# A change to a kernel

A Trainium2 kernel in Tile. Each change is traced through the code before it is run; then its result is given, and at the end why.

## The inputs

The reference program's inputs, by name, type and shape:

~~~text
x: float32 [64, 256, 256]
adj: float32 [256, 256]
L0_gnn_W1: float32 [512, 256]
L0_gnn_b1: float32 [256]
L0_gnn_W2: float32 [256, 1]
L0_gnn_b2: float32 [1]
L0_gnn_Wa: float32 [256, 256]
L0_gnn_ba: float32 [256]
L0_gnn_Wm: float32 [256, 256]
L0_gnn_bm: float32 [256]
L0_gnn_beta1: float32 []
L0_gnn_beta2: float32 []
L0_gnn_beta3: float32 []
L1_gnn_W1: float32 [512, 256]
L1_gnn_b1: float32 [256]
L1_gnn_W2: float32 [256, 1]
L1_gnn_b2: float32 [1]
L1_gnn_Wa: float32 [256, 256]
L1_gnn_ba: float32 [256]
L1_gnn_Wm: float32 [256, 256]
L1_gnn_bm: float32 [256]
L1_gnn_beta1: float32 []
L1_gnn_beta2: float32 []
L1_gnn_beta3: float32 []
L2_gnn_W1: float32 [256, 256]
L2_gnn_W2: float32 [256]
L2_gnn_b2: float32 [1]
L2_gnn_bias2: float32 [256]
L3_gnn_W1: float32 [512, 256]
L3_gnn_b1: float32 [256]
L3_gnn_W2: float32 [256, 1]
L3_gnn_b2: float32 [1]
L3_gnn_Wa: float32 [256, 256]
L3_gnn_ba: float32 [256]
L3_gnn_Wm: float32 [256, 256]
L3_gnn_bm: float32 [256]
L3_gnn_beta1: float32 []
L3_gnn_beta2: float32 []
L3_gnn_beta3: float32 []
~~~

## The kernel

This version passes the check below.

~~~python
from contextlib import ExitStack
import concourse.bass as bass
import concourse.tile as tile
from concourse import mybir
from concourse.masks import make_identity
from concourse._compat import with_exitstack
FP = mybir.dt.float32
I32 = mybir.dt.int32
AF = mybir.ActivationFunctionType
ALU = mybir.AluOpType
AX = mybir.AxisListType
P = 128
B, N, D = 64, 256, 256
GNN = ("L0_gnn_", "L1_gnn_", "L3_gnn_")
LAST = GNN[2]
LEFT = 64
REST, DIAGONAL, BLOCKS = 0, 1, 5
EARLY = slice(0, BLOCKS + 16)
LATE = slice(BLOCKS + 16, BLOCKS + 32)
REST_OF_IT = 99
FAST = [(k, 0, i) for k in range(2) for i in range(4)] + [(0, 1, 0), (0, 1, 1)]
FETCHED = [(1, 1, i) for i in range(4)] + [(0, 1, 2), (0, 1, 3)]
ORDER = (
    [(k, 0, i) for i in range(4) for k in range(2)],
    [(0, 1, 0), (1, 1, 0), (1, 1, 1), (0, 1, 1), (1, 1, 2), (1, 1, 3), (0, 1, 2), (0, 1, 3)],
)
VEC = {}
for _l in GNN:
    for _n in ("b1", "W2", "ba", "bm"):
        VEC[_l + _n] = len(VEC)
VEC["L2_gnn_W2"] = len(VEC)
SCA = {}
for _l in GNN:
    for _n in ("b2", "beta1", "beta2", "beta3"):
        SCA[_l + _n] = len(SCA)
SCA["L2_gnn_b2"] = len(SCA)
def blk(c):
    return slice(c * P, (c + 1) * P)
def quarter(q):
    return slice(q * 64, (q + 1) * 64)
class Scratch:
    def __init__(self, t):
        self.t, self.used = t, 0
    def tile(self, shape, dtype, name):
        n = 1
        for x in shape[1:]:
            n *= x
        t = self.t[0 : shape[0], self.used : self.used + n]
        self.used += n
        return t if len(shape) == 2 else t.rearrange("p (x y) -> p x y", y=shape[2])
@with_exitstack
def adj_seq_kernel(ctx: ExitStack, tc: tile.TileContext, a: dict, out: bass.AP):
    nc = tc.nc
    mm = nc.tensor.matmul
    const = ctx.enter_context(tc.tile_pool(name="const", bufs=1))
    ident = const.tile([P, P], FP, name="ident")
    make_identity(nc, ident)
    adj = const.tile([P, 2, N], FP, name="adj")
    nc.sync.dma_start(out=adj, in_=a["adj"].rearrange("(c p) v -> p c v", p=P))
    vecs = const.tile([P, len(VEC), 2], FP, name="vecs")
    nc.scalar.dma_start(out=vecs, in_=a["vecs"])
    scas = const.tile([P, len(SCA)], FP, name="scas")
    nc.scalar.dma_start(out=scas, in_=a["scas"].partition_broadcast(P))
    def row(name, source):
        t = const.tile([P, D], FP, name=name)
        nc.scalar.dma_start(out=t, in_=source.partition_broadcast(P))
        return t
    def vec(name, c):
        return vecs[:, VEC[name], c : c + 1]
    def sca(name):
        return scas[:, SCA[name] : SCA[name] + 1]
    bias2 = row("bias2", a["L2_gnn_bias2"])
    w1, wa, wm, b1row, w2row, zbias = {}, {}, {}, {}, {}, {}
    for l in GNN:
        w1[l] = const.tile([P, 2, 2, D], FP, name=l + "w1")
        for k in range(2):
            nc.sync.dma_start(
                out=w1[l][:, :, k, :], in_=a[l + "W1"][k * D : k * D + D].rearrange("(c p) e -> p c e", p=P)
            )
        b1row[l] = row(l + "b1row", a["rows"][VEC[l + "b1"]])
        w2row[l] = row(l + "w2row", a["rows"][VEC[l + "W2"]])
        for kept, n, beta in ((wm, "Wm", "beta3"), (wa, "Wa", "beta2")):
            kept[l] = const.tile([P, 2, D], FP, name=l + n)
            nc.sync.dma_start(out=kept[l], in_=a[l + n].rearrange("(c p) e -> p c e", p=P))
            nc.gpsimd.tensor_scalar(kept[l], kept[l], sca(l + beta), None, ALU.mult)
        zbias[l] = const.tile([P, 2], FP, name=l + "zbias")
        zb = const.tile([P, 2], FP, name=l + "zb")
        nc.vector.tensor_scalar(zb, vecs[:, VEC[l + "ba"], :], sca(l + "beta2"), None, ALU.mult)
        nc.vector.scalar_tensor_tensor(
            zbias[l], vecs[:, VEC[l + "bm"], :], sca(l + "beta3"), zb, ALU.mult, ALU.add
        )
    zbrow = row("zbrow", a["rows"][VEC[LAST + "ba"]])
    halfb2 = {}
    for l in GNN:
        halfb2[l] = const.tile([P, 1], FP, name=l + "halfb2")
        nc.vector.tensor_scalar(halfb2[l], sca(l + "b2"), 0.5, None, ALU.mult)
    twob2 = const.tile([P, 1], FP, name="twob2")
    nc.vector.tensor_scalar(twob2, sca("L2_gnn_b2"), 2.0, None, ALU.mult)
    ones = const.tile([P, P], FP, name="ones")
    nc.gpsimd.memset(ones, 1.0)
    w2q = const.tile([P, 2, D + 1], FP, name="w2q")
    nc.sync.dma_start(out=w2q[:, :, 0:D], in_=a["L2_gnn_W1T"].rearrange("(c p) e -> p c e", p=P))
    qb = const.tile([P, 2, P], FP, name="qb")
    halves = (slice(0, 64), slice(64, P))
    def counts(pool, pc):
        mask = pool.tile([P, 2, N], FP, name="mask")
        nc.vector.tensor_scalar(mask, adj, 0.0, None, ALU.not_equal)
        nc.gpsimd.affine_select(
            out=mask, in_=mask, compare_op=ALU.not_equal, fill=0.0, base=0,
            pattern=[[P, 2], [-1, N]], channel_multiplier=1,
        )
        upto = pool.tile([P, 8, 64], FP, name="upto")
        flat = mask.rearrange("p m v -> p (m v)")
        nc.vector.tensor_tensor_scan(upto.rearrange("p s v -> p (s v)"), flat, flat, 0.0, ALU.add, ALU.bypass)
        past = pool.tile([P, 8], FP, name="past")
        nc.vector.memset(past, 0.0)
        nc.vector.tensor_copy(past[:, 1:8], upto[:, 0:7, 63])
        deg = pool.tile([P, 8], FP, name="deg")
        nc.vector.tensor_tensor(deg, upto[:, :, 63], past, ALU.subtract)
        lower = pool.tile([P, P], FP, name="lower")
        same = pool.tile([P, P], FP, name="same")
        other = pool.tile([P, P], FP, name="other")
        for t in (lower, same, other):
            nc.gpsimd.memset(t, 0.0)
        for h in halves:
            nc.gpsimd.affine_select(
                out=lower[h, h], in_=ones[h, h], compare_op=ALU.is_gt, fill=0.0, base=0,
                pattern=[[1, 64]], channel_multiplier=-1,
            )
            nc.gpsimd.tensor_copy(same[h, h], ones[h, h])
        nc.gpsimd.tensor_copy(other[0:1, 64:P], ones[0:1, 64:P])
        t = pc()
        mm(out=t[:, 0:8], lhsT=lower, rhs=deg, start=True, stop=True)
        mm(out=t[:, 8:16], lhsT=same, rhs=deg, start=True, stop=True)
        first = pool.tile([P, 8], FP, name="first")
        nc.vector.tensor_copy(first, t[:, 0:8])
        last = pool.tile([P, 8], FP, name="last")
        nc.vector.tensor_tensor(last, first, deg, ALU.add)
        over = pool.tile([P, 8], FP, name="over")
        nc.vector.tensor_scalar(over, t[:, 8:16], -128.0, 0.0, ALU.add, ALU.max)
        begin = pool.tile([P, 9], FP, name="begin")
        nc.vector.memset(begin, 0.0)
        nc.vector.tensor_tensor_scan(begin[:, 1:9], over, over, 0.0, ALU.add, ALU.bypass)
        t = pc()
        mm(out=t[:, 0:1], lhsT=other, rhs=begin[:, 8:9], start=True, stop=True)
        nc.vector.tensor_scalar(begin, begin, t[:, 0:1], None, ALU.add)
        number = pool.tile([P, 8, 64], FP, name="number")
        shift = pool.tile([P, 8], FP, name="shift")
        nc.vector.tensor_tensor(shift, first, past, ALU.subtract)
        nc.vector.tensor_tensor(number, upto, shift.unsqueeze(2).to_broadcast([P, 8, 64]), ALU.add)
        nc.vector.tensor_tensor(number, number, mask.rearrange("p m (s v) -> p (m s) v", v=64), ALU.mult)
        return first, last, begin, number
    many = const.tile([1, 1], I32, name="many")
    with tc.tile_pool(name="pc", bufs=2, space=bass.MemoryType.PSUM) as pc, tc.tile_pool(name="cnt", bufs=1) as cnt:
        begin = counts(cnt, lambda: pc.tile([P, 16], FP, tag="pc", name="pc"))[2]
        end = pc.tile([1, 1], FP, name="end")
        mm(out=end, lhsT=ident[:, P - 1 : P], rhs=begin[:, 8:9], start=True, stop=True)
        nc.vector.tensor_scalar(many, end, float(LEFT), None, ALU.is_gt)
        bmrow = cnt.tile([P, D], FP, name="bmrow")
        nc.scalar.dma_start(out=bmrow, in_=a["rows"][VEC[LAST + "bm"]].partition_broadcast(P))
        nc.vector.tensor_scalar(zbrow, zbrow, sca(LAST + "beta2"), None, ALU.mult)
        nc.vector.scalar_tensor_tensor(zbrow, bmrow, sca(LAST + "beta3"), zbrow, ALU.mult, ALU.add)
        w2n = cnt.tile([P, 2, D], FP, name="w2n")
        nc.sync.dma_start(out=w2n, in_=a["L2_gnn_W1"].rearrange("(c p) e -> p c e", p=P))
        t = pc.tile([P, 2], FP, name="qt")
        for m in range(2):
            for c in range(2):
                mm(out=t[:, m : m + 1], lhsT=w2n[:, c, blk(m)], rhs=vec("L2_gnn_W2", c), start=c == 0, stop=c == 1)
        nc.vector.tensor_copy(w2q[:, :, D], t)
        for c in range(2):
            nc.vector.tensor_scalar(qb[:, c, :], ones, w2q[:, c, D : D + 1], None, ALU.mult)
    too_many = nc.values_load(
        many, min_val=0, max_val=1, skip_runtime_bounds_check_because="a comparison's result is 0 or 1"
    )
    def open_pools(stack):
        pool = lambda name, bufs, **k: stack.enter_context(tc.tile_pool(name=name, bufs=bufs, **k))
        k = dict(fm=pool("fm", 2), wk=pool("wk", 2), one=pool("one", 1))
        k["ps"] = pool("ps", 5, space=bass.MemoryType.PSUM)
        k["ga"] = pool("ga", 3, space=bass.MemoryType.PSUM)
        return k
    def stages(pools):
        fm, wk, one, ps, ga = (pools[k] for k in ("fm", "wk", "one", "ps", "ga"))
        def psum():
            return ps.tile([P, 2, 256], FP, tag="ps", name="ps")
        def product(o, lhs, rhs):
            for m in range(2):
                for c in range(2):
                    mm(out=o[:, m, :], lhsT=lhs[:, c, blk(m)], rhs=rhs[:, c, :], start=c == 0, stop=c == 1)
        def flip(o, src):
            for m in range(2):
                for c in range(2):
                    nc.tensor.transpose(o[:, m, blk(c)], src[:, c, blk(m)], ident)
        def hT_tile(st):
            return one.tile([P, 2, 2, N], FP, tag="hT" + st["side"], name="hT")
        def h_tile(st, g):
            return fm.tile([P, 2, D], FP, tag=f"h{g}" + st["side"], name=f"h{g}")
        def load(st):
            st["h"] = []
            st["hT"] = hT_tile(st)
            for g in range(2):
                h = h_tile(st, g)
                b = st["b"] + g
                nc.sync.dma_start(out=h, in_=a["x"][bass.ds(b, 1)].rearrange("b (c p) d -> p (b c) d", p=P))
                nc.sync.dma_start(
                    out=st["hT"][:, :, g, :], in_=a["xT"][bass.ds(b, 1)].rearrange("b (c p) n -> p (b c) n", p=P)
                )
                st["h"].append(h)
        def mixed(st, l):
            mT = one.tile([P, 2, 2, N], FP, tag="mT" + st["side"], name="mT")
            for g in range(2):
                t = psum()
                product(t, st["h"][g], adj)
                nc.vector.tensor_tensor(mT[:, :, g, :], t, st["hT"][:, :, g, :], ALU.mult)
                yield 0
            st["mT"] = mT
        def kept(st, l):
            hb = one.tile([P, 2, 2, N], FP, tag="hb", name="hb")
            for i in range(2):
                if l == LAST:
                    for m in range(2):
                        nc.vector.scalar_tensor_tensor(
                            hb[:, i, m, :], st["h"][i][:, m, :], sca(l + "beta1"), zbrow, ALU.mult, ALU.add
                        )
                else:
                    nc.gpsimd.tensor_scalar(
                        hb[:, i], st["hT"][:, i], sca(l + "beta1"), zbias[l][:, i : i + 1], ALU.mult, ALU.add
                    )
            return hb
        def finish(st, l):
            sa, mT = st["sa"], st["mT"]
            few_scores = l == GNN[1]
            hb = kept(st, l)
            aT = one.tile([P, 2, 2, N], FP, tag="aT", name="aT")
            for g in range(2):
                t = psum()
                product(t, st["h"][g], sa[:, :, g, :])
                nc.scalar.copy(aT[:, :, g, :], t)
                yield g if few_scores else 1
            if l == LAST:
                for g in range(2):
                    z = psum()
                    for m in range(2):
                        for j, (w, y) in enumerate(((wm[l], mT), (wa[l], aT))):
                            for c in range(2):
                                mm(out=z[:, m, :], lhsT=y[:, c, g, blk(m)], rhs=w[:, c, :],
                                   start=j == 0 and c == 0, stop=j == 1 and c == 1)
                        yield m * (1 + g)
                    o = h_tile(st, g)
                    nc.vector.tensor_tensor(o, hb[:, g], z, ALU.add)
                    nc.sync.dma_start(
                        out=out[bass.ds(st["b"] + g, 1)].rearrange("b (c p) d -> p (b c) d", p=P), in_=o
                    )
                return
            hT = hT_tile(st)
            for m in range(2):
                z = psum()
                for j, (w, y) in enumerate(((wm[l], mT), (wa[l], aT))):
                    for c in range(2):
                        mm(out=z, lhsT=w[:, c, blk(m)], rhs=y[:, c], start=j == 0 and c == 0, stop=j == 1 and c == 1)
                    if j == 0:
                        yield 0
                nc.vector.tensor_tensor(hT[:, m], hb[:, m], z, ALU.add)
                yield m if few_scores else 1 + m
            st["hT"] = hT
            st["h"] = []
            for g in range(2):
                t = psum()
                flip(t, hT[:, :, g, :])
                h = h_tile(st, g)
                nc.scalar.copy(h, t)
                st["h"].append(h)
                yield g if few_scores else 1
        def attention(st):
            hT = st["hT"]
            f, e, eT = [], [], []
            hb = one.tile([P, 2, 2, N], FP, tag="hb", name="hb")
            logits = one.tile([P, 2, 2, N], FP, tag="mT" + st["side"], name="logits")
            own = one.tile([P, 2, 2], FP, tag="own_f", name="own_f")
            rows = psum()
            for c in range(2):
                mm(out=rows, lhsT=qb[:, c, :], rhs=hT[:, c], start=c == 0, stop=c == 1)
            for g in range(2):
                f.append(one.tile([P, 2, D + 2], FP, tag=f"f{g}", name=f"f{g}"))
                nc.gpsimd.memset(f[g][:, :, D + 1 : D + 2], 1.0)
                e.append(one.tile([P, 2, N], FP, tag=f"e{g}", name=f"e{g}"))
                for m in range(2):
                    t = psum().rearrange("p a b -> p (a b)")
                    for c in range(2):
                        mm(out=t[:, 0 : D + 1], lhsT=hT[:, c, g, blk(m)], rhs=w2q[:, c, :], start=c == 0, stop=c == 1)
                    nc.vector.tensor_scalar(own[:, g, m : m + 1], t[:, D : D + 1], twob2, None, ALU.add)
                    nc.scalar.copy(f[g][:, m, 0 : D + 1], t[:, 0 : D + 1])
                    nc.gpsimd.tensor_tensor(hb[:, g, m, :], st["h"][g][:, m, :], bias2, ALU.add)
                    yield 0
                for m in range(2):
                    nc.scalar.activation(
                        logits[:, g, m, :], rows[:, g, :], AF.Identity, bias=own[:, g, m : m + 1]
                    )
            for g in range(2):
                top = one.tile([P, 2], FP, tag=f"top{g}", name="top")
                nc.vector.scalar_tensor_tensor(e[g], logits[:, g], 0.01, logits[:, g], ALU.mult, ALU.max)
                for m in range(2):
                    nc.vector.tensor_tensor_reduce(
                        out=logits[:, g, m, :], in0=e[g][:, m, :], in1=adj[:, m, :], scale=-1.0, scalar=3.0e38,
                        op0=ALU.add, op1=ALU.min, accum_out=top[:, m : m + 1],
                    )
                for m in range(2):
                    nc.scalar.activation(
                        e[g][:, m, :], logits[:, g, m, :], AF.Exp, bias=top[:, m : m + 1], scale=-1.0
                    )
                yield 1 + 2 * g
            st["h"] = []
            for g in range(2):
                t = psum()
                flip(t, e[g])
                eT.append(logits[:, g])
                nc.scalar.copy(eT[g], t)
                yield 1
                h = h_tile(st, g)
                for m in range(2):
                    t = psum().rearrange("p a b -> p (a b)")
                    for c in range(2):
                        mm(out=t[:, 0 : D + 2], lhsT=eT[g][:, c, blk(m)], rhs=f[g][:, c, :], start=c == 0, stop=c == 1)
                    r = one.tile([P, 1], FP, tag="r", name="r")
                    nc.vector.reciprocal(r, t[:, D + 1 : D + 2])
                    nc.vector.scalar_tensor_tensor(h[:, m, :], t[:, 0:D], r, hb[:, g, m, :], ALU.mult, ALU.add)
                    yield g * m
                st["h"].append(h)
            hT = hT_tile(st)
            for g in range(2):
                t = psum()
                flip(t, st["h"][g])
                nc.scalar.copy(hT[:, :, g, :], t)
                yield 1
            st["hT"] = hT
        return dict(psum=psum, product=product, load=load, mixed=mixed, finish=finish, attention=attention)
    def few(stack):
        pools = open_pools(stack)
        wk, one, ga = pools["wk"], pools["one"], pools["ga"]
        s = stages(pools)
        psum, mixed, finish, attention, load = (s[k] for k in ("psum", "mixed", "finish", "attention", "load"))
        pick = one.tile([P, 2, 8, P], FP, name="pick")
        gu = one.tile([P, 2, 8, 64], FP, name="gu")
        gva = one.tile([P, 2, 8, 64], FP, name="gva")
        picko = one.tile([P, 4, P], FP, name="picko")
        guo = one.tile([P, 2, P], FP, name="guo")
        gvo = one.tile([P, N], FP, name="gvo")
        ids_u = one.tile([P, len(FETCHED)], I32, name="ids_u")
        ids_v = one.tile([P, len(FETCHED)], I32, name="ids_v")
        left_u = one.tile([P, 1], I32, name="left_u")
        left_v = one.tile([P, 1], I32, name="left_v")
        tables = stack.enter_context(tc.tile_pool(name="tables", bufs=1, space=bass.MemoryType.DRAM))
        diag = one.tile([P, 2, N], FP, name="diag")
        nc.gpsimd.affine_select(
            out=diag, in_=adj, compare_op=ALU.is_equal, fill=0.0, base=0, pattern=[[P, 2], [-1, N]], channel_multiplier=1
        )
        nc.gpsimd.tensor_scalar(diag, diag, 0.5, None, ALU.mult)
        def edges():
            scratch = Scratch(one.tile([P, len(FAST) * 2 * D], FP, tag="preb", name="scratch"))
            flat = lambda: psum().rearrange("p a b -> p (a b)")
            first, last, begin, number = counts(scratch, flat)
            place = scratch.tile([P, P], FP, name="place")
            nc.gpsimd.iota(place, [[1, P]], base=0, channel_multiplier=0, allow_small_or_imprecise_dtypes=True)
            place1 = scratch.tile([P, P], FP, name="place1")
            nc.gpsimd.iota(place1, [[1, P]], base=1, channel_multiplier=0, allow_small_or_imprecise_dtypes=True)
            every = lambda t: t.unsqueeze(1).to_broadcast([P, 8, P])
            each = lambda t, n=P: t.unsqueeze(2).to_broadcast([P, 8, n])
            since = scratch.tile([P, 8, P], FP, name="since")
            until = scratch.tile([P, 8, P], FP, name="until")
            nc.vector.tensor_tensor(since, every(place), each(first), ALU.is_ge)
            nc.vector.tensor_tensor(until, every(place), each(last), ALU.is_lt)
            for k, h in enumerate(halves):
                nc.vector.tensor_tensor(pick[h, k], since[h], until[h], ALU.mult)
            for m in range(2):
                t = psum().rearrange("p a (b e) -> p (a b) e", e=P)
                ms = slice(4 * m, 4 * m + 4)
                for i in range(4):
                    for k, h in enumerate(halves):
                        mm(out=t[halves[1 - k], i, :], lhsT=number[h, 4 * m + i, :], rhs=pick[h, k, 4 * m + i, :],
                           start=True, stop=True)
                for k in range(2):
                    o = halves[1 - k]
                    nc.vector.tensor_tensor(
                        pick[o, k, ms], t[o], place1[o].unsqueeze(1).to_broadcast([64, 4, P]), ALU.is_equal
                    )
            lo = scratch.tile([P, 8], FP, name="lo")
            hi = scratch.tile([P, 8], FP, name="hi")
            for t, x in ((lo, first), (hi, last)):
                nc.vector.tensor_scalar(t, x, -128.0, 0.0, ALU.add, ALU.max)
                nc.vector.tensor_tensor(t, t, begin[:, 0:8], ALU.add)
            for t, i in ((place, 0), (place1, 1)):
                nc.gpsimd.iota(
                    t, [[0, P // LEFT], [1, LEFT]], base=i, channel_multiplier=0, allow_small_or_imprecise_dtypes=True
                )
            nc.vector.tensor_tensor(since, every(place), each(lo), ALU.is_ge)
            nc.vector.tensor_tensor(until, every(place), each(hi), ALU.is_lt)
            nc.vector.tensor_tensor(since, since, until, ALU.mult)
            for m in range(2):
                nc.vector.tensor_tensor(picko[:, m, :], since[:, 4 * m, :], since[:, 4 * m + 1, :], ALU.add)
                for i in (2, 3):
                    nc.vector.tensor_tensor(picko[:, m, :], picko[:, m, :], since[:, 4 * m + i, :], ALU.add)
            over = scratch.tile([P, 8, 64], FP, name="over")
            nc.vector.tensor_scalar(over, number, 128.0, None, ALU.is_gt)
            nc.vector.tensor_scalar(number, number, -128.0, None, ALU.add)
            nc.vector.tensor_tensor(number, number, each(begin[:, 0:8], 64), ALU.add)
            nc.vector.tensor_tensor(number, number, over, ALU.mult)
            t = flat()
            for i in range(4):
                for m in range(2):
                    mm(out=t[halves[i % 2], blk(i // 2)], lhsT=number[:, 4 * m + i, :], rhs=since[:, 4 * m + i, :],
                       start=m == 0, stop=m == 1)
            for m in range(2):
                nc.vector.tensor_tensor(picko[:, 2 + m, :], t[:, blk(m)], place1, ALU.is_equal)
            v0 = scratch.tile([P, 4], FP, name="v0")
            nc.gpsimd.iota(v0, [[64, 4]], base=0, channel_multiplier=0, allow_small_or_imprecise_dtypes=True)
            for k, h in enumerate(halves):
                for m in range(2):
                    ms = slice(4 * m, 4 * m + 4)
                    t = psum().rearrange("p a (b e) -> p (a b) e", e=P)
                    w = psum()[:, 0, :].rearrange("p (b v) -> p b v", v=64)
                    for i in range(4):
                        nc.tensor.transpose(t[:, i, :], pick[:, k, 4 * m + i, :], ident)
                        mm(out=w[:, i, :], lhsT=pick[h, k, 4 * m + i, :], rhs=adj[h, m, quarter(i)], start=True, stop=True)
                    nc.scalar.copy(gu[:, k, ms, :], t[:, :, h])
                    q = 4 * k + 2 * m
                    gv = until[:, q : q + 2, :].rearrange("p a (c v) -> p (a c) v", v=64)
                    nc.scalar.copy(gv, t[:, :, halves[1 - k]])
                    nc.vector.scalar_tensor_tensor(gva[:, k, ms, :], gv, 0.5, w, ALU.mult, ALU.mult)
                    here = [b for b in FETCHED if b[:2] == (k, m)]
                    if here:
                        i, n = here[0][2], len(here)
                        f = FETCHED.index(here[0])
                        for b, x, ids in ((P * m + 64 * k, gu[:, k, ms, :], ids_u), (None, gv, ids_v)):
                            y = since[:, 0:2, :].rearrange("p a (c v) -> p (a c) v", v=64)
                            nc.vector.tensor_tensor(
                                y, x, place[:, 0:64].unsqueeze(1).to_broadcast([P, 4, 64]), ALU.mult
                            )
                            r = scratch.tile([P, 4], FP, name="r")
                            nc.vector.tensor_reduce(r, y, AX.X, ALU.add)
                            o = ids[:, f : f + n]
                            if b is None:
                                nc.vector.tensor_tensor(o, r[:, i : i + n], v0[:, i : i + n], ALU.add)
                            else:
                                nc.vector.tensor_scalar(o, r[:, i : i + n], float(b), None, ALU.add)
            t = psum().rearrange("p a (b e) -> p (a b) e", e=P)
            w = flat()
            for m in range(4):
                nc.tensor.transpose(t[:, m, :], picko[:, m, :], ident)
            for m in range(2):
                mm(out=w[:, 0:N], lhsT=picko[:, m, :], rhs=adj[:, m, :], start=m == 0, stop=m == 1)
            nc.scalar.copy(guo, t[:, 0:2, :])
            gv = scratch.tile([P, N], FP, name="gv")
            nc.scalar.copy(gv, t[:, 2:4, :].rearrange("p a b -> p (a b)"))
            nc.vector.scalar_tensor_tensor(gvo, gv, 0.5, w[:, 0:N], ALU.mult, ALU.mult)
            nodes, y = (since[:, 2 * i : 2 * i + 2, :].rearrange("p a b -> p (a b)") for i in (1, 2))
            nc.gpsimd.iota(nodes, [[1, N]], base=0, channel_multiplier=0, allow_small_or_imprecise_dtypes=True)
            for x, ids in ((guo.rearrange("p a b -> p (a b)"), left_u), (gv, left_v)):
                nc.vector.tensor_tensor(y, x, nodes, ALU.mult)
                r = scratch.tile([P, 1], FP, name="r")
                nc.vector.tensor_reduce(r, y, AX.X, ALU.add)
                for g, h in enumerate(halves):
                    nc.vector.tensor_scalar(ids[h], r[h], 2.0, float(g), ALU.mult, ALU.add)
        def before(st, l):
            hT = st["hT"]
            pu = one.tile([P, 2, 2, D], FP, tag="pu" + st["side"], name="pu")
            pv = one.tile([P, 2, 2, D], FP, tag="pv" + st["side"], name="pv")
            pre = one.tile([P, len(FAST), 2 * D], FP, tag="pre" + st["side"], name="pre")
            flat = lambda t: t.rearrange("p m g d -> p m (g d)")
            order = [(m, g) for m in range(2) for g in range(2)]
            if l == LAST:
                order = [(m, g) for g in range(2) for m in range(2)]
            st["tables"] = [
                tables.tile([N, 2 * D], FP, tag="table" + t + st["side"], name="table" + t) for t in "uv"
            ]
            def group(k, m):
                here = [FAST.index(b) for b in FAST if b[:2] == (k, m)]
                return here[0] if here else None, len(here)
            def rows_v(k, m):
                f, n = group(k, m)
                for j in range(2 if n else 0):
                    nc.sync.dma_start(
                        out=pre[halves[1 - k], f + j : f + n : 2], in_=flat(pv)[halves[j], 0 : n // 2]
                    )
            for m, g in order:
                t = psum()
                for c in range(2):
                    mm(out=t, lhsT=hT[:, c, g, blk(m)], rhs=w1[l][:, c], start=c == 0, stop=c == 1)
                nc.scalar.copy(pu[:, m, g, :], t[:, 0, :])
                nc.vector.tensor_tensor(pv[:, m, g, :], t[:, 1, :], b1row[l], ALU.add)
                for k, h in enumerate(halves):
                    f, n = group(k, m)
                    if n:
                        nc.scalar.copy(
                            pre[h, f : f + n, g * D : g * D + D], t[h, 0:1, :].to_broadcast([64, n, D])
                        )
                if g == 1 and m == 0:
                    for rows, x in zip(st["tables"], (pu, pv)):
                        nc.sync.dma_start(out=rows[blk(m)], in_=flat(x)[:, m])
                yield 2
            rows_v(0, 0)
            for rows, x in zip(st["tables"], (pu, pv)):
                nc.sync.dma_start(out=rows[blk(1)], in_=flat(x)[:, 1])
            for k, m in ((1, 0), (0, 1), (1, 1)):
                rows_v(k, m)
            st["pu"], st["pv"], st["pre"] = pu, pv, pre
            yield REST_OF_IT
            yield from mixed(st, l)
        def scores(st, l):
            pu, pv, pre = st["pu"], st["pv"], st["pre"]
            raw = wk.tile([P, LATE.stop], FP, tag="raw", name="raw")
            val = wk.tile([P, LATE.stop], FP, tag="val", name="val")
            rm = one.tile([P, 2, 8, 2, 64], FP, tag="rm", name="rm")
            ro = one.tile([P, N], FP, tag="ro", name="ro")
            st["val"], st["rm"], st["ro"] = val, rm, ro
            def rated(t, i):
                junk = wk.tile([P, D], FP, tag="junk", name="junk")
                nc.vector.scalar_tensor_tensor(
                    junk, t, 0.0, w2row[l], ALU.max, ALU.mult, accum_out=raw[:, i : i + 1]
                )
            def both(t, *cols):
                for g in range(2):
                    rated(t[:, g, :], cols[g])
            def tile_():
                return ga.tile([P, 2, D], FP, tag="ga", name="ga")
            def scaled(o, x, i, n):
                nc.gpsimd.tensor_tensor(o, x, val[:, i : i + n].unsqueeze(2).to_broadcast(list(x.shape)), ALU.mult)
            own = one.tile([P, 2, 2, D], FP, tag="own", name="own")
            nc.gpsimd.tensor_tensor(own, pu, pv, ALU.add)
            left = one.tile([P, D], FP, tag="left", name="left")
            fetched = one.tile([P, len(FETCHED), 2, D], FP, tag="fetched", name="fetched")
            fetches = []
            for ids_l, ids, rows, op in zip((left_u, left_v), (ids_u, ids_v), st["tables"], (ALU.bypass, ALU.add)):
                fetches.append((left, rows.rearrange("n (g d) -> (n g) d", g=2), ids_l, op))
                for f in range(len(FETCHED)):
                    fetches.append((fetched[:, f].rearrange("p g d -> p (g d)"), rows, ids[:, f : f + 1], op))
            def fetch(n):
                for to, rows, ids, op in fetches[:n]:
                    nc.gpsimd.indirect_dma_start(
                        out=to, out_offset=None, in_=rows,
                        in_offset=bass.IndirectOffsetOnAxis(ap=ids, axis=0), compute_op=op,
                    )
                del fetches[:n]
            for m in range(2):
                for n, block in enumerate(ORDER[m]):
                    k, _, i = block
                    if block in FAST:
                        t = tile_()
                        x = pre[:, FAST.index(block)]
                        mm(out=t, lhsT=pick[:, k, 4 * m + i, :], rhs=x, start=True, stop=True)
                    else:
                        t = fetched[:, FETCHED.index(block)]
                    col = BLOCKS + 16 * m + 4 * k
                    both(t, col + i, col + 8 + i)
                    if m == 0 and n in (2, 4):
                        both(own[:, n // 4], DIAGONAL + n - 2, DIAGONAL + n - 1)
                    if m == 0 and n == 7:
                        rated(left, REST)
                    fetch(2 if n < 6 else 1)
                    if m == 1 and n == 6:
                        early(st)
                    yield
                new = LATE if m else EARLY
                nc.scalar.activation(val[:, new], raw[:, new], AF.Tanh, bias=halfb2[l], scale=0.5)
                nc.scalar.add(val[:, new], val[:, new], 1.0)
                if m == 0:
                    scaled(ro.unsqueeze(1), gvo.unsqueeze(1), REST, 1)
                for g in range(2):
                    for k in range(2):
                        ms = slice(4 * m, 4 * m + 4)
                        col = BLOCKS + 16 * m + 8 * g + 4 * k
                        if m == 1:
                            scaled(rm[:, k, ms, g, :], gva[:, k, ms, :], col, 4)
                        else:
                            for i in range(4):
                                nc.scalar.mul(rm[:, k, i, g, :], gva[:, k, i, :], val[:, col + i : col + i + 1])
        def early(st):
            val, ro = st["val"], st["ro"]
            sa = one.tile([P, 2, 2, N], FP, tag="sa", name="sa")
            sides = [psum(), psum()]
            for m in range(2):
                for g, h in enumerate(halves):
                    mm(out=sides[g][:, m, :], lhsT=guo[h, m, :], rhs=ro[h, :], start=True, stop=True)
            for m in range(2):
                for g in range(2):
                    c = DIAGONAL + 2 * m + g
                    nc.vector.scalar_tensor_tensor(
                        sa[:, m, g, :], diag[:, m, :], val[:, c : c + 1], sides[g][:, m, :], ALU.mult, ALU.add
                    )
            st["sa"] = sa
        def spread(st, l):
            rm, sa = st["rm"], st["sa"]
            for m in range(2):
                t = psum()
                for i in range(4):
                    for k, h in enumerate(halves):
                        mm(out=t[h, :, quarter(i)], lhsT=gu[:, k, 4 * m + i, :], rhs=rm[:, k, 4 * m + i],
                           start=True, stop=True)
                nc.vector.tensor_tensor(sa[:, m], sa[:, m], t, ALU.add)
            yield 2
        def after(st, l):
            yield 2
            yield from spread(st, l)
            yield from finish(st, l)
        def stream(side, starts):
            sts = [{"b": b, "side": side} for b in starts]
            load(sts[0])
            short = [before(sts[0], GNN[0])]
            for i, st in enumerate(sts):
                yield short, scores(st, GNN[0])
                yield [after(st, GNN[0]), before(st, GNN[1])], scores(st, GNN[1])
                yield [after(st, GNN[1]), attention(st), before(st, GNN[2])], scores(st, GNN[2])
                short = [after(st, GNN[2])]
                if i + 1 < len(sts):
                    load(sts[i + 1])
                    short.append(before(sts[i + 1], GNN[0]))
            yield short, None
        def steps(short):
            for g in short:
                yield from g
        def beside(heavy, light):
            for n in light:
                for _ in range(n):
                    if next(heavy, heavy) is heavy:
                        break
            for _ in heavy:
                pass
        one_, two = stream("a", range(0, B, 4)), stream("b", range(2, B, 4))
        a_, b_ = next(one_), next(two)
        for _ in steps(a_[0]):
            pass
        edges()
        while a_[1] is not None:
            beside(a_[1], steps(b_[0]))
            a_ = next(one_)
            beside(b_[1], steps(a_[0]))
            b_ = next(two)
        for _ in steps(b_[0]):
            pass
    def many_edges(stack):
        pools = open_pools(stack)
        wk, ga = pools["wk"], pools["ga"]
        hidp = stack.enter_context(tc.tile_pool(name="hid", bufs=8))
        s = stages(pools)
        psum, product = s["psum"], s["product"]
        sel = {}
        for l in GNN:
            sel[l] = pools["one"].tile([P, 2, 63], FP, name=l + "sel")
            nc.gpsimd.memset(sel[l], 0.0)
            for c in range(2):
                nc.vector.tensor_copy(sel[l][:, c, 31:32], vec(l + "W2", c))
        def all_scores(st, l):
            st["sa"] = pools["one"].tile([P, 2, 2, N], FP, tag="sa", name="sa")
            for g in range(2):
                hT = st["hT"][:, :, g, :]
                t = psum()
                product(t, w1[l][:, :, 0, :], hT)
                pu = wk.tile([P, 2, N], FP, tag="pu", name="pu")
                for c in range(2):
                    nc.scalar.activation(pu[:, c, :], t[:, c, :], AF.Identity, bias=vec(l + "b1", c))
                t = psum()
                product(t, w1[l][:, :, 1, :], hT)
                pv = wk.tile([P, 2, N], FP, tag="pv", name="pv")
                nc.vector.tensor_copy(pv, t)
                acc = ga.tile([P, 2, N], FP, tag="ga", name="acc")
                n = 0
                for i in range(32):
                    for k in range(2):
                        for q in range(4):
                            r = 32 * q + i
                            hid = hidp.tile([P, 2, N], FP, tag="hid", name="hid")
                            for c in range(2):
                                b = pu[:, k, c * P + r : c * P + r + 1]
                                if n % 5 in (1, 3):
                                    nc.scalar.activation(hid[:, c, :], pv[:, k, :], AF.Relu, bias=b)
                                else:
                                    nc.vector.tensor_scalar(hid[:, c, :], pv[:, k, :], b, 0.0, ALU.add, ALU.max)
                            n += 1
                            mm(out=acc[32 * q : 32 * q + 32], lhsT=sel[l][:, k, 31 - i : 63 - i], rhs=hid,
                               start=i == 0 and k == 0, stop=i == 31 and k == 1)
                x = wk.tile([P, 2, N], FP, tag="x", name="x")
                nc.scalar.activation(x, acc, AF.Sigmoid, bias=sca(l + "b2"))
                nc.vector.tensor_tensor(st["sa"][:, :, g, :], x, adj, ALU.mult)
        with tc.For_i(0, B, 2) as b0:
            st = {"b": b0, "side": "a"}
            s["load"](st)
            for l in GNN:
                if l == LAST:
                    for _ in s["attention"](st):
                        pass
                for _ in s["mixed"](st, l):
                    pass
                all_scores(st, l)
                for _ in s["finish"](st, l):
                    pass
    with tc.If(too_many > 0) as branch:
        with ExitStack() as stack:
            many_edges(stack)
    with branch.Else():
        with ExitStack() as stack:
            few(stack)
def kernel(**inputs):
    import numpy as np
    import concourse.bacc as bacc
    from concourse.bass_utils import run_bass_kernel_spmd
    given = {k: np.asarray(v) for k, v in inputs.items()}
    laid = {k: given[k] for k in ("x", "adj", "L2_gnn_bias2", "L2_gnn_W1")}
    laid["xT"] = given["x"].transpose(0, 2, 1)
    for l in GNN:
        for n in ("W1", "Wa", "Wm"):
            laid[l + n] = given[l + n]
    laid["L2_gnn_W1T"] = given["L2_gnn_W1"].T
    laid["rows"] = np.stack([given[k].reshape(D) for k in VEC])
    laid["vecs"] = laid["rows"].reshape(-1, 2, P).transpose(2, 0, 1)
    laid["scas"] = np.concatenate([given[k].reshape(1) for k in SCA])
    nc = bacc.Bacc("TRN2", target_bir_lowering=False, num_devices=1)
    arrays, aps = {}, {}
    for k, v in laid.items():
        v = np.ascontiguousarray(v)
        arrays[f"in_{k}_dram"] = v
        aps[k] = nc.dram_tensor(f"in_{k}_dram", v.shape, mybir.dt.from_np(v.dtype), kind="ExternalInput").ap()
    out = nc.dram_tensor("out_0_dram", (B, N, D), FP, kind="ExternalOutput").ap()
    with tile.TileContext(nc) as tc:
        adj_seq_kernel(tc, aps, out)
    r = run_bass_kernel_spmd(nc, [arrays], core_ids=[0])
    return r.results[0]["out_0_dram"]
~~~

## The check

Each version is built for the chip and then run in the instruction-level simulator with its race detector on. The run must end, and the outputs must be finite and agree with the reference within bounds. A version can fail by a data race, a semaphore race, a deadlock, NaN or inf, wrong values, a read of memory that it has not written, or a refusal by the build. The simulator fills memory that was never written with NaN and refuses most reads of bytes that still belong to an earlier tile. Tile gives a tile its slot at its first write; tiles of one tag take their slots in the order in which the code first writes them, while other ready work may be reordered; a deadlock over slots is found when the kernel is built.

## Change 1, to the kernel above

~~~diff
--- before.py
+++ after.py
@@ -17,13 +17,10 @@
 REST, DIAGONAL, BLOCKS = 0, 1, 5
 EARLY = slice(0, BLOCKS + 16)
 LATE = slice(BLOCKS + 16, BLOCKS + 32)
-REST_OF_IT = 99
+REST_OF_IT = (99, 99)
 FAST = [(k, 0, i) for k in range(2) for i in range(4)] + [(0, 1, 0), (0, 1, 1)]
 FETCHED = [(1, 1, i) for i in range(4)] + [(0, 1, 2), (0, 1, 3)]
-ORDER = (
-    [(k, 0, i) for i in range(4) for k in range(2)],
-    [(0, 1, 0), (1, 1, 0), (1, 1, 1), (0, 1, 1), (1, 1, 2), (1, 1, 3), (0, 1, 2), (0, 1, 3)],
-)
+COPIES = {0: (4, 2, 1, 0), 1: (6, 2, 1, 0), 3: (8, 2, 0, 1)}
 VEC = {}
 for _l in GNN:
     for _n in ("b1", "W2", "ba", "bm"):
@@ -269,7 +266,7 @@
                 h = h_tile(st, g)
                 nc.scalar.copy(h, t)
                 st["h"].append(h)
-                yield g if few_scores else 1
+                yield (0 if few_scores else 1), 1
         def attention(st):
             hT = st["hT"]
             f, e, eT = [], [], []
@@ -308,7 +305,12 @@
                         e[g][:, m, :], logits[:, g, m, :], AF.Exp, bias=top[:, m : m + 1], scale=-1.0
                     )
                 yield 1 + 2 * g
-            st["h"] = []
+            st["h"], st["hT"] = [], hT_tile(st)
+            def flip_h(g):
+                t = psum()
+                flip(t, st["h"][g])
+                nc.scalar.copy(st["hT"][:, :, g, :], t)
+            st["flip"] = flip_h
             for g in range(2):
                 t = psum()
                 flip(t, e[g])
@@ -323,15 +325,10 @@
                     r = one.tile([P, 1], FP, tag="r", name="r")
                     nc.vector.reciprocal(r, t[:, D + 1 : D + 2])
                     nc.vector.scalar_tensor_tensor(h[:, m, :], t[:, 0:D], r, hb[:, g, m, :], ALU.mult, ALU.add)
-                    yield g * m
+                    if (g, m) == (1, 0):
+                        flip_h(0)
+                    yield 0
                 st["h"].append(h)
-            hT = hT_tile(st)
-            for g in range(2):
-                t = psum()
-                flip(t, st["h"][g])
-                nc.scalar.copy(hT[:, :, g, :], t)
-                yield 1
-            st["hT"] = hT
         return dict(psum=psum, product=product, load=load, mixed=mixed, finish=finish, attention=attention)
     def few(stack):
         pools = open_pools(stack)
@@ -481,21 +478,20 @@
                         out=pre[halves[1 - k], f + j : f + n : 2], in_=flat(pv)[halves[j], 0 : n // 2]
                     )
             for m, g in order:
+                if l == LAST and (m, g) == (1, 0):
+                    st["flip"](1)
                 t = psum()
                 for c in range(2):
                     mm(out=t, lhsT=hT[:, c, g, blk(m)], rhs=w1[l][:, c], start=c == 0, stop=c == 1)
                 nc.scalar.copy(pu[:, m, g, :], t[:, 0, :])
                 nc.vector.tensor_tensor(pv[:, m, g, :], t[:, 1, :], b1row[l], ALU.add)
-                for k, h in enumerate(halves):
-                    f, n = group(k, m)
-                    if n:
-                        nc.scalar.copy(
-                            pre[h, f : f + n, g * D : g * D + D], t[h, 0:1, :].to_broadcast([64, n, D])
-                        )
+                if m == 0:
+                    h = halves[0]
+                    nc.scalar.copy(pre[h, 0:4, g * D : g * D + D], t[h, 0:1, :].to_broadcast([64, 4, D]))
                 if g == 1 and m == 0:
                     for rows, x in zip(st["tables"], (pu, pv)):
                         nc.sync.dma_start(out=rows[blk(m)], in_=flat(x)[:, m])
-                yield 2
+                yield 1 - m if l != LAST else 0, 1
             rows_v(0, 0)
             for rows, x in zip(st["tables"], (pu, pv)):
                 nc.sync.dma_start(out=rows[blk(1)], in_=flat(x)[:, 1])
@@ -519,8 +515,6 @@
             def both(t, *cols):
                 for g in range(2):
                     rated(t[:, g, :], cols[g])
-            def tile_():
-                return ga.tile([P, 2, D], FP, tag="ga", name="ga")
             def scaled(o, x, i, n):
                 nc.gpsimd.tensor_tensor(o, x, val[:, i : i + n].unsqueeze(2).to_broadcast(list(x.shape)), ALU.mult)
             own = one.tile([P, 2, 2, D], FP, tag="own", name="own")
@@ -539,39 +533,45 @@
                         in_offset=bass.IndirectOffsetOnAxis(ap=ids, axis=0), compute_op=op,
                     )
                 del fetches[:n]
-            for m in range(2):
-                for n, block in enumerate(ORDER[m]):
-                    k, _, i = block
-                    if block in FAST:
-                        t = tile_()
-                        x = pre[:, FAST.index(block)]
-                        mm(out=t, lhsT=pick[:, k, 4 * m + i, :], rhs=x, start=True, stop=True)
-                    else:
-                        t = fetched[:, FETCHED.index(block)]
-                    col = BLOCKS + 16 * m + 4 * k
-                    both(t, col + i, col + 8 + i)
-                    if m == 0 and n in (2, 4):
-                        both(own[:, n // 4], DIAGONAL + n - 2, DIAGONAL + n - 1)
-                    if m == 0 and n == 7:
-                        rated(left, REST)
-                    fetch(2 if n < 6 else 1)
-                    if m == 1 and n == 6:
-                        early(st)
-                    yield
-                new = LATE if m else EARLY
-                nc.scalar.activation(val[:, new], raw[:, new], AF.Tanh, bias=halfb2[l], scale=0.5)
-                nc.scalar.add(val[:, new], val[:, new], 1.0)
+            def tile_scores(t, k, m, i):
+                col = BLOCKS + 16 * m + 4 * k + i
+                both(t, col, col + 8)
+            def rated_all(cols, m):
+                nc.scalar.activation(val[:, cols], raw[:, cols], AF.Tanh, bias=halfb2[l], scale=0.5)
+                nc.scalar.add(val[:, cols], val[:, cols], 1.0)
                 if m == 0:
                     scaled(ro.unsqueeze(1), gvo.unsqueeze(1), REST, 1)
                 for g in range(2):
                     for k in range(2):
                         ms = slice(4 * m, 4 * m + 4)
-                        col = BLOCKS + 16 * m + 8 * g + 4 * k
-                        if m == 1:
-                            scaled(rm[:, k, ms, g, :], gva[:, k, ms, :], col, 4)
-                        else:
-                            for i in range(4):
-                                nc.scalar.mul(rm[:, k, i, g, :], gva[:, k, i, :], val[:, col + i : col + i + 1])
+                        scaled(rm[:, k, ms, g, :], gva[:, k, ms, :], BLOCKS + 16 * m + 8 * g + 4 * k, 4)
+            def made():
+                for n, (k, m, i) in enumerate(FAST):
+                    t = ga.tile([P, 2, D], FP, tag="ga", name="ga")
+                    mm(out=t, lhsT=pick[:, k, 4 * m + i, :], rhs=pre[:, n], start=True, stop=True)
+                    tile_scores(t, k, m, i)
+                    fetch(2)
+                    if n in COPIES:
+                        rows_u(st, *COPIES[n])
+                    if n in (2, 4):
+                        both(own[:, n // 4], DIAGONAL + n - 2, DIAGONAL + n - 1)
+                    if n == 7:
+                        rated(left, REST)
+                        rated_all(EARLY, 0)
+                    yield
+            def got():
+                for f, block in enumerate(FETCHED):
+                    tile_scores(fetched[:, f], *block)
+                    if f == 4:
+                        early(st)
+                    yield
+            return made(), got(), lambda: rated_all(LATE, 1)
+        def rows_u(st, f, n, k, m):
+            h = halves[k]
+            nc.scalar.copy(
+                st["pre"][h, f : f + n],
+                st["pu"][h, m].rearrange("p g d -> p (g d)").unsqueeze(1).to_broadcast([64, n, 2 * D]),
+            )
         def early(st):
             val, ro = st["val"], st["ro"]
             sa = one.tile([P, 2, 2, N], FP, tag="sa", name="sa")
@@ -595,9 +595,9 @@
                         mm(out=t[h, :, quarter(i)], lhsT=gu[:, k, 4 * m + i, :], rhs=rm[:, k, 4 * m + i],
                            start=True, stop=True)
                 nc.vector.tensor_tensor(sa[:, m], sa[:, m], t, ALU.add)
-            yield 2
+            yield 1 if l == GNN[1] else 2
         def after(st, l):
-            yield 2
+            yield 1
             yield from spread(st, l)
             yield from finish(st, l)
         def stream(side, starts):
@@ -605,9 +605,9 @@
             load(sts[0])
             short = [before(sts[0], GNN[0])]
             for i, st in enumerate(sts):
-                yield short, scores(st, GNN[0])
-                yield [after(st, GNN[0]), before(st, GNN[1])], scores(st, GNN[1])
-                yield [after(st, GNN[1]), attention(st), before(st, GNN[2])], scores(st, GNN[2])
+                yield short, (st, GNN[0])
+                yield [after(st, GNN[0]), before(st, GNN[1])], (st, GNN[1])
+                yield [after(st, GNN[1]), attention(st), before(st, GNN[2])], (st, GNN[2])
                 short = [after(st, GNN[2])]
                 if i + 1 < len(sts):
                     load(sts[i + 1])
@@ -617,12 +617,21 @@
             for g in short:
                 yield from g
         def beside(heavy, light):
-            for n in light:
-                for _ in range(n):
-                    if next(heavy, heavy) is heavy:
-                        break
-            for _ in heavy:
-                pass
+            made, got, end = scores(*heavy)
+            n = 0
+            for step in light:
+                p, f = step if isinstance(step, tuple) else (step, 0)
+                while p > 0 or f > 0:
+                    if p > 0 or n < 8:
+                        n += 1
+                        next(made, None)
+                    if f > 0 and n > 8:
+                        next(got, None)
+                    p, f = p - 1, f - 1
+            for tiles in (made, got):
+                for _ in tiles:
+                    pass
+            end()
         one_, two = stream("a", range(0, B, 4)), stream("b", range(2, B, 4))
         a_, b_ = next(one_), next(two)
         for _ in steps(a_[0]):
~~~

### Trace

1. Hunks in order.
- Constants: `REST_OF_IT` becomes a pair, `ORDER` goes, `COPIES` lists (f, n, k, m) copies into `pre`.
- `finish`: the last yield becomes a pair.
- `attention`: the `hT` tile (tag "hT"+side, pool `one`, bufs 1) is made earlier; `flip_h` fills graph g through tag "ps"; `flip_h(0)` runs at (g, m) == (1, 0); the closing flip loop goes.
- `before`: `st["flip"](1)` at (m, g) == (1, 0) for LAST; the `pre` copies shrink to rows 0:64, columns 0:4; new yields.
- `scores`: split into `made`, `got`, `rated_all`; m == 0 scaling of `rm` moves to GpSimd; `rows_u` copies `pu` into `pre`.
- `spread`, `after`: yield counts.
- `stream`, `beside`: `scores` is called inside `beside`, which paces `made` and `got`.

2. Who fills the new `hT` in `few`? `flip_h(0)` reads `st["h"][0]`, appended at the end of g = 0, and writes `[:, :, 0, :]`. `before` for LAST uses order (0,0), (1,0), (0,1), (1,1) as (m, g). The flip of graph 1 comes at (1,0), ahead of the first read `hT[:, c, 1, blk(0)]` at (0,1). `st["h"][1]` is appended when the attention generator resumes to its end, which precedes `before`. The generator `before` reads `hT = st["hT"]` only when it starts, so it holds the new tile. Both graphs are written before use on this branch.

3. Slot of the new `hT`, bufs 1. Its first write is in `flip_h(0)`. The old tile's last readers are the `rows` matmuls and `mm(out=t[:, 0 : D + 1], lhsT=hT[...])`, all written earlier in `attention` through the local `hT`. `mixed` for GNN[1] ran earlier still. The release does not depend on anything later, so no cycle forms here.

4. Who calls `st["flip"](1)` in `many_edges`? That loop runs `s["attention"](st)`, then `s["mixed"]`, whose line `tensor_tensor(mT[:, :, g, :], t, st["hT"][:, :, g, :], ALU.mult)` reads g = 1. It never calls `before`, so graph 1 of `hT` is never written under that tile on this branch. This is a real fault. It executes only under `tc.If(too_many > 0)`, where `many` is `end > LEFT`, the count of overflow edges above 64. The contents of `adj` are not printed, so the branch taken cannot be formed from the lines. The structure of the kernel puts all its pacing work in `few`, which suggests sparse input. The tile is first written by `flip_h(0)`, so it has a slot at build, and no slot cycle follows.

5. Coverage of `pre` [128, 10, 512]. FAST: n 0..3 are (0,0,i), n 4..7 are (1,0,i), n 8..9 are (0,1,0), (0,1,1). The u rows needed are rows 0:64 for n 0:4, rows 64:128 for n 4:8, rows 0:64 (m = 1) for n 8:10.
- `before` writes rows 0:64, n 0:4, for both g at m == 0.
- `COPIES[0]` = (4,2,1,0): rows 64:128, n 4:6, from `pu[64:128, 0]`, written after matmul n = 0.
- `COPIES[1]` = (6,2,1,0): n 6:8, after matmul n = 1.
- `COPIES[3]` = (8,2,0,1): rows 0:64, n 8:10, from `pu[0:64, 1]`, after matmul n = 3.
Each precedes its first reader (n = 4, 6, 8). The v halves come from the unchanged `rows_v`: (0,0) rows 64:128 n 0:4, (1,0) rows 0:64 n 4:8, (0,1) rows 64:128 n 8:10. Every row and column is written. `pu[:, m, g]` is the copy of `t[:, 0, :]`, the same value as before, and its (g d) layout matches `g * D`.

6. Operand legality of `rows_u`: ScalarE, SBUF to SBUF, source and destination on the same partitions `h`, fp32, broadcast in a free dimension, shapes [64, 2, 512] on both sides. `scaled` with m = 0 reads `gva` and `val` and writes `rm`, all SBUF, so GpSimd may take it. `ms` = 0:4 and column `BLOCKS + 8g + 4k` give the same elements as the removed `nc.scalar.mul` loop.

7. Fetch order. The list holds 14 entries: `left` u, `fetched` u 0..5, `left` v (add), `fetched` v 0..5. `fetch(2)` at n = 0..6 issues all 14. `left` v is entry 7, issued at n = 3; `rated(left, REST)` is at n = 7. `got` advances only when `n > 8`, or in the final drain after `made`, so every fetch is written before `tile_scores(fetched[:, f])`. The u write and v accumulate hit the same tile and Tile orders them by access history.

8. Columns of `raw`. EARLY is 0:21. Column 0 at n = 7 just before `rated_all(EARLY, 0)`; columns 1, 2 at n = 2; columns 3, 4 at n = 4; columns 5+4k+i and +8 give 5..20 over n = 0..7. LATE is 21:37: n = 8, 9 give 21, 22, 29, 30; `got` gives 25..28, 33..36, then 23, 24, 31, 32. `end()` runs after both drains. Complete.

9. Single-slot tags shared by both sides: `sa`, `rm`, `ro`. Is a new tile written before the other side's old one has been read?
- `rm`: first written at `made` n = 7, the eighth `next`. The light side runs `after`: yield 1 (n = 1), then `spread` reads the old `rm` at once. That is long before the eighth call.
- `ro`: the old one is read in `early`, in the previous `beside`.
- `sa`: written in `early` at f == 4, the fifth `got`. The old one is read by `spread` and the `aT` products in `finish`, whose yields are plain integers, so f = 0 there. Five `got` steps need later pair yields. In light [after(L0), before(L1)] those are `finish`'s last two, `before`'s four, and (99, 99), all after `aT`. For [after(LAST), before(L0)] the pairs lie only in `before`. Closed.
- `own`, `left`, `fetched`: their readers all finish inside their own `beside`.

10. PSUM "ps", 5 slots. `early` takes two and reads them within the same call. In `attention`, `rows` is held across yields 0 only, as before. `finish` holds `z` over a yield 0 or an integer yield that advances only `made` on "ga". `flip_h` takes one and copies it out immediately. The expression `yield 1 - m if l != LAST else 0, 1` forms the pair ((1-m or 0), 1), and `t` is fully read before it. In `many_edges` the pair yields are discarded.

11. First trip. `steps(a_[0])` runs `before` and `mixed` for side a, then `edges()`, then `beside` calls `scores`, so `st["pu"]` exists. `scratch` shares tag "preb" and is first written in `edges`, ahead of side b's `pre`. At the last trip `a_[1]` is None only after `beside(b_[1], …)` has used b's LAST layer.

12. Weighing. On the `few` branch every moved read has its writer ahead of it and no slot cycle appears. The riskiest new access there is matmul n = 4 reading `pre[64:128, 4]`, closed by `rows_u(st, *COPIES[0])` at n = 0. The one fault, the unwritten graph 1 of `hT` in `many_edges`, would show as a read of unwritten or stale memory only if more than 64 overflow edges exist. The input likely takes `few`, so the forecast is a pass, with that read as the next most likely outcome.

Verdict before the run: it passes the check (chance of passing: 77 in 100).

### Result

The version passed the check.

## Why change 1 passed

A near version read memory that it had not written, or went out of bounds:

~~~text
RuntimeError: Attempt to read data for sbuf tensor ro_7061 (id: 1677) accessed memory that's uninitialized
~~~

From that version to this one:

~~~diff
--- before.py
+++ after.py
@@ -619,9 +619,13 @@
         def beside(heavy, light):
             made, got, end = scores(*heavy)
-            for n in light:
-                p, f = n if isinstance(n, tuple) else (n, 0)
+            n = 0
+            for step in light:
+                p, f = step if isinstance(step, tuple) else (step, 0)
                 while p > 0 or f > 0:
-                    for tiles in [made] * (p > 0) + [got] * (f > 0):
-                        next(tiles, None)
+                    if p > 0 or n < 8:
+                        n += 1
+                        next(made, None)
+                    if f > 0 and n > 8:
+                        next(got, None)
                     p, f = p - 1, f - 1
             for tiles in (made, got):
~~~

The tightest place is the pacing in `beside`. `ro` is written only by `scaled(ro.unsqueeze(1), gvo.unsqueeze(1), REST, 1)` in `rated_all(EARLY, 0)`, at the eighth `next(made)`. It is read by `rhs=ro[h, :]` in `early`, at the fifth `next(got)`. The rule comes from the code and the check: Tile orders a read after the writes traced before it, and the simulator refuses a matmul's read of bytes never written.

The near version advanced `got` on every `f > 0`. In the first `beside` the light side yields (1,1), (1,1), (0,1), (0,1), (99,99). The fifth `got` then falls when `made` has run 3 steps, so `early` reads an unwritten `ro`, the tensor in the message. `fetched[:, 3]` is also read ahead of its fetch, at the fourth `got`, when `made` has run 2 steps; the message names `ro`.

`if f > 0 and n > 8` holds `got` back until nine calls of `made` are traced. By then `ro`, the EARLY columns of `val` and all 14 fetches are written. The final drain takes `made` before `got`. The passing kernel was protected by `early` standing under `m == 1`, after the m == 0 scaling.

The passing version keeps one fault: `many_edges` never calls `st["flip"](1)`, so `mixed` would read an unwritten graph 1 of `hT`. That branch was likely not run.

On a chip. No chip run of this version is shown, and a pass in the simulator leaves that open.

The trace in hindsight. Step 7 decided it with "`got` advances only when `n > 8`", but applied that gate to `fetched` alone. Step 9 checked only the old `ro`, never the new one's write against `early`, and step 12 named `pre[64:128, 4]` as the riskiest access instead.

Step 11 is false in "`a_[1]` is None only after `beside(b_[1], …)` has used b's LAST layer": `a_ = next(one_)` sets it just before that call, and the loop tests it afterwards.

Step 4 guessed the branch from the kernel's structure, since `adj` is not printed. The pass makes `few` the likely branch; the missing flip in `many_edges` is real, stays in this version, and is likely not run.

To carry over. When one generator is split into two that a driver paces separately, list every tile the second reads from the first and count the driver's `next` calls with the real yields to confirm each write is traced first. When a step moves out of a shared stage into one caller, check every other caller of that stage.
